# A change to a kernel

A Trainium2 kernel in raw Bass. Each change is traced through the code before it is run; then its result is given, and at the end why.

## The inputs

From the reference program:

~~~python
kernel_name = 'mk_hybrid_d2_jaxref_r8_49b8dd'
~~~

The reference program's inputs, by name, type and shape:

~~~text
L0_attn_a_x: float32 [4, 256, 256]
L0_attn_a_Wq: float32 [256, 256]
L0_attn_a_Wk: float32 [256, 256]
L0_attn_a_Wv: float32 [256, 256]
L0_attn_a_Wg: float32 [256, 256]
L0_attn_a_Wp: float32 [256, 256]
L0_attn_b_norm_scale: float32 [256]
L0_attn_b_conv_w: float32 [256, 1, 4]
L0_attn_b_conv_b: float32 [256]
L0_attn_b_in_proj_w: float32 [768, 256]
L0_attn_b_dt_bias: float32 [256]
L0_attn_b_head_mix: float32 [16, 16]
L0_attn_b_out_proj_w: float32 [256, 256]
L0_ffn_w_gate: float32 [256, 8]
L0_ffn_w1: float32 [8, 256, 512]
L0_ffn_w3: float32 [8, 256, 512]
L0_ffn_w2: float32 [8, 512, 256]
L1_attn_a_W_qkv: float32 [768, 256]
L1_attn_a_b_qkv: float32 [768]
L1_attn_a_W_out: float32 [256, 256]
L1_attn_a_b_out: float32 [256]
L1_attn_b_Wq: float32 [256, 2048]
L1_attn_b_Wk: float32 [256, 2048]
L1_attn_b_Wv: float32 [256, 2048]
L1_attn_b_Wa: float32 [256, 2048]
L1_attn_b_ba: float32 [2048]
L1_attn_b_Wb: float32 [256, 16]
L1_attn_b_bb: float32 [16]
L1_attn_b_Wg: float32 [256, 2048]
L1_attn_b_Wo: float32 [2048, 256]
L1_attn_b_qconv_w: float32 [2048, 4]
L1_attn_b_qconv_b: float32 [2048]
L1_attn_b_kconv_w: float32 [2048, 4]
L1_attn_b_kconv_b: float32 [2048]
L1_attn_b_vconv_w: float32 [2048, 4]
L1_attn_b_vconv_b: float32 [2048]
L1_attn_b_ln_g: float32 [128]
L1_attn_b_ln_b: float32 [128]
L1_ffn_w_ln1: float32 [256]
L1_ffn_wq: float32 [256, 256]
L1_ffn_bq: float32 [256]
L1_ffn_wk: float32 [256, 256]
L1_ffn_bk: float32 [256]
L1_ffn_wv: float32 [256, 256]
L1_ffn_bv: float32 [256]
L1_ffn_wo: float32 [256, 256]
L1_ffn_w_ln2: float32 [256]
L1_ffn_w_router: float32 [256, 8]
L1_ffn_w_gate_e: float32 [8, 256, 176]
L1_ffn_w_up_e: float32 [8, 256, 176]
L1_ffn_w_down_e: float32 [8, 176, 256]
L1_ffn_w_sh_gate: float32 [256, 704]
L1_ffn_w_sh_up: float32 [256, 704]
L1_ffn_w_sh_down: float32 [704, 256]
L1_ffn_w_sh_eg: float32 [256, 1]
~~~

## The kernel

This version passes the check below. Parts that the changes do not touch are left out, as marked.

~~~python
import numpy as np
import concourse.bass as bass
from concourse import mybir
from contextlib import ExitStack
FP32 = mybir.dt.float32
PART = mybir.dt.float32r
BF16 = mybir.dt.bfloat16
ALU = mybir.AluOpType
ACT = mybir.ActivationFunctionType
AX = mybir.AxisListType
P = 128
B, T, D = 4, 256, 256
# ... lines 13 to 24 left out
        self.engine, self.sem, self.count, self.base = engine, sem, 0, 0
# ... lines 26 to 29 left out
class Core:
    def __init__(self, nc, ctx, args):
# ... lines 32 to 38 left out
        self.ident = sb("ident", [P, P])
        self.PS = ctx.enter_context(nc.psum_tensor("PS", [P, 8, NB], FP32))
# ... lines 41 to 63 left out
        I = EXPERT
# ... lines 65 to 74 left out
        self.core, self.nc, self.name = core, core.nc, name
# ... lines 76 to 89 left out
def setup(core):
    nc, s = core.nc, Stage(core, "setup")
    x_in, filled = s.sem("x_in"), s.sem("filled")
    with nc.Block() as block:
# ... lines 94 to 98 left out
        def _(pool):
# ... lines 100 to 104 left out
            nc.gpsimd.memset(core.ident[:], 0.0).then_inc(filled, 1)
            pool.wait_ge(filled, 4)
            nc.gpsimd.affine_select(out=core.ident[:], in_=core.ident[:], compare_op=ALU.not_equal,
# ... lines 108 to 120 left out
class Norm:
    def __init__(self, core, s, layer=True, rms_eps=None, weight=None, hidden=None, scratch=None):
        self.core, self.layer, self.rms_eps, self.weight = core, layer, rms_eps, weight
        self.src = core.X if layer else core.XN
        self.H = core.XN[:] if hidden is None else hidden
        self.use = 1 if layer and rms_eps is not None else 0
# ... lines 127 to 153 left out
        nc, mv, XT, PS = self.core.nc, self.mv, self.core.XT, self.core.PS
# ... lines 155 to 200 left out
        nc, mv, XT, PS = self.core.nc, self.mv, self.core.XT, self.core.PS
# ... lines 202 to 229 left out
    def tensor(self, pe):
        nc, PS = self.core.nc, self.core.PS
        for i in range(16):
            nc.tensor.transpose(PS[:, 4, 0:P], self.core.ident[:], self.core.ident[:])
        for q in range(2):
            h = self.half(q)
            for i in range(h.start, h.stop):
# ... lines 237 to 240 left out
                for k in range(KD):
                    last = nc.tensor.transpose(PS[:, 2 * k + q, (i - h.start) * P:(i - h.start + 1) * P],
                                               self.H[:, i, k * P:(k + 1) * P], self.core.ident[:])
# ... lines 244 to 251 left out
    nc, a, X, XT, PS = core.nc, core.a, core.X, core.XT, core.PS
# ... lines 253 to 383 left out
def moe(core, a="L0_ffn_"):
    nc, args, X, XN, XT, PS = core.nc, core.a, core.X, core.XN, core.XT, core.PS
    EW = core.EW
    I = EXPERT
# ... lines 388 to 401 left out
    before = s.sb("before", [P, P], BF16)
# ... lines 403 to 437 left out
    with nc.Block() as block:
# ... lines 439 to 483 left out
        def _(pe):
# ... lines 485 to 503 left out
            def turn(t):
# ... lines 505 to 508 left out
                for k in range(KD):
                    last = nc.tensor.transpose(PS[:, 0, k * P:(k + 1) * P], XS[:, t, k * P:(k + 1) * P], core.ident[:])
# ... lines 511 to 528 left out
            def turn_hidden(t):
# ... lines 530 to 532 left out
                for k in range(MI):
                    last = nc.tensor.transpose(PS[:, 1, k * P:(k + 1) * P], H[:, t % 2, k * P:(k + 1) * P], core.ident[:])
# ... lines 535 to 656 left out
def conv_scan(core):
    nc, a, X, XN, XT, PS = core.nc, core.a, core.X, core.XN, core.XT, core.PS
# ... lines 659 to 700 left out
    with nc.Block() as block:
# ... lines 702 to 735 left out
        def _(dve):
# ... lines 737 to 757 left out
            c.then(nc.vector.tensor_reduce(IM[:], core.ident[:].rearrange("p (h d) -> p d h", d=HD), AX.X, ALU.add))
# ... lines 759 to 886 left out
def softmax_attention(core, q, k, v, bq, bk, bv, wo, bo, rope, swapped, dst, **norm_args):
    nc, XT, PS = core.nc, core.XT, core.PS
# ... lines 889 to 939 left out
    with nc.Block() as block:
# ... lines 941 to 966 left out
        def _(pool):
# ... lines 968 to 971 left out
            nc.gpsimd.tensor_copy(IB[:], core.ident[:]).then_inc(consts, 1)
# ... lines 973 to 990 left out
        def _(pe):
# ... lines 992 to 1037 left out
            def turn(g, r):
# ... lines 1039 to 1046 left out
                for i in range(4):
                    last = nc.tensor.transpose(PS[:, 4 + r % 2, i * P:(i + 1) * P],
                                               PR[:, u % (2 * ROWS), i * P:(i + 1) * P], core.ident[:])
# ... lines 1050 to 1068 left out
            def back(i):
# ... lines 1070 to 1072 left out
                for j in range(4):
                    last = nc.tensor.transpose(PS[:, 7, j * P:(j + 1) * P], OC[:, j * P:(j + 1) * P], core.ident[:])
                last.then_inc(back_mm, 1)
            def columns(i):
                pe.wait_ge(on_d, i + 1)
                for kk in range(KD):
                    last = nc.tensor.transpose(PS[:, 7, kk * P:(kk + 1) * P],
                                               ON[:].rearrange("p h d -> p (h d)")[:, kk * P:(kk + 1) * P], core.ident[:])
# ... lines 1081 to 1117 left out
        def _(act):
# ... lines 1119 to 1121 left out
            nc.scalar.activation(warm[:], core.ident[:, 0:1], ACT.Exp)
# ... lines 1123 to 1164 left out
        def _(dve):
            norm.vector(dve)
            c = Chain(dve, chain_v)
            c.then(nc.vector.tensor_reduce(HALF[:], core.ident[:].rearrange("p (r e d) -> p e r d", e=2, d=HD), AX.XY,
# ... lines 1169 to 1244 left out
def routed_ffn(core):
    nc, a, X, XN, XT, PS = core.nc, core.a, core.X, core.XN, core.XT, core.PS
    I, SH = 176, 704
# ... lines 1248 to 1275 left out
    g_in, r_mm, log_d, sub_d, exp_d, chain_v, route_d, wt_mm, wt_d, wt_out, res_d = (s.sem(n) for n in (
        "g_in", "r_mm", "log_d", "sub_d", "exp_d", "chain_v", "route_d", "wt_mm", "wt_d", "wt_out", "res_d"))
# ... lines 1278 to 1311 left out
    with nc.Block() as block:
        @block.sync
        def _(sp):
# ... lines 1315 to 1325 left out
            sp.wait_ge(wt_d, 1)
# ... lines 1327 to 1360 left out
        def _(pe):
# ... lines 1362 to 1370 left out
            nc.tensor.transpose(PS[0:NT * R, 6, 0:P], weight[:].rearrange("p i r -> p (i r)"),
                                core.ident[:]).then_inc(wt_mm, 1)
            pe.wait_ge(wt_d, 1)
# ... lines 1374 to 1412 left out
            for i in range(NT):
                pe.wait_ge(yt_ev, KD * (i // 4 + 1))
                for k in range(KD):
                    last = nc.tensor.transpose(PS[:, 4 + i // 2, (i % 2) * D + k * P:(i % 2) * D + (k + 1) * P],
                                               YT[:, k, i * P:(i + 1) * P], core.ident[:])
# ... lines 1418 to 1420 left out
        def _(act):
# ... lines 1422 to 1431 left out
            nc.scalar.copy(WT[:], PS[0:NT * R, 6, 0:P]).then_inc(wt_d, 1)
# ... lines 1433 to 1506 left out
def delta_attention(core):
    nc, a, X, XN, XT, PS = core.nc, core.a, core.X, core.XN, core.XT, core.PS
# ... lines 1509 to 1517 left out
    NR = 4
# ... lines 1519 to 1532 left out
    S = sb("S", [P, BH, HD])
# ... lines 1534 to 1589 left out
    with nc.Block() as block:
# ... lines 1591 to 1651 left out
        def _(dve):
# ... lines 1653 to 1660 left out
            nc.vector.tensor_scalar(CEN[:], core.ident[:], -1.0 / HD, None, ALU.add)
# ... lines 1662 to 1666 left out
            nc.vector.tensor_reduce(SAME[:], core.ident[:].rearrange("p (k b s) -> p b k s", b=B, s=C), AX.XY, ALU.add)
            nc.vector.tensor_reduce(SAMEH[:], core.ident[:].rearrange("p (k b s) -> p b k s", b=2 * B, s=HC), AX.XY, ALU.add)
# ... lines 1669 to 1673 left out
    each = {"p_mm": 4 * H, "ev_d": 3 * H, "tap0": 2 * H, "tap_v": H, "tap_c": 6 * H, "conv_d": 3 * H, "act_d": 3 * H, "raw_d": H, "a_d": 1,
            "k_d": H, "gr_mm": 4, "gr_d": 4, "st_mm": NO * NS, "st_dv": NO * NS // 2, "st_da": NO * NS // 2, "f_mm": NO * NS,
            "f_d": NO * NS, "ds_d": NO, "dd_d": NC, "mk_d": NC, "mq_d": NC, "fp_d": NO * (NI - 1), "wdec_d": NO * (NI - 1), "kt_mm": NO * NR,
            "kr_d": NO * NR, "w_d": NC, "base_d": NC, "q_d": NC, "o_d": NC, "wt_mm": NR * NO, "wt_d": NR * NO,
            "kc_d": NO, "ch_mm": NO, "ch_d": NO, "cn_mm": 2 * NO, "cn_d": 2 * NO, "gh_d": NO, "gn_d": NO * NI, "wh_d": NC, "ht_mm": NC, "nh_d": NC,
            "res_mm": NC, "res_d": NC, "nw_mm": NO * HOPS, "nw_d": NO * HOPS, "nat_d": NO,
            "rest_mm": NO * (NI - 1), "up_mm": NO * NR, "sdec_d": NO, "sadd_d": NO * NR, "gate_mm": H, "gate_d": H, "cen_mm": NW,
# ... lines 1681 to 1684 left out
    (p_mm, ev_d, tap0, tap_v, tap_c, conv_d, act_d, raw_d, a_d, k_d, gr_mm, gr_d,
     st_mm, st_dv, st_da, f_mm, f_d, ds_d, dd_d, mk_d, mq_d, fp_d, wdec_d, kt_mm, kr_d,
     w_d, base_d, q_d, o_d, wt_mm, wt_d, kc_d, ch_mm, ch_d, cn_mm, cn_d, gh_d, gn_d, wh_d, ht_mm, nh_d,
# ... lines 1688 to 1697 left out
    beside = lambda o, jj: (range(NR) if jj == 1 else (), range(GATED[jj - 1] if jj else 0, GATED[jj]) if o else ())
# ... lines 1699 to 1704 left out
    with nc.Block() as block:
# ... lines 1706 to 1917 left out
        def _(pe):
# ... lines 1919 to 1943 left out
            def state_t(n, o, g):
# ... lines 1945 to 1947 left out
                for i in range(SB_):
                    last = nc.tensor.transpose(PS[:, 6 + g % 2, i * P:(i + 1) * P], S[:, SB_ * g + i, :], core.ident[:])
# ... lines 1950 to 1959 left out
            def key_rows(n, o, r):
                if r >= 2:
                    pe.wait_ge(kr_d, n * NO * NR + NR * o + r - 1)
                for i in range(4):
                    h = 4 * r + i
                    last = nc.tensor.transpose(PS[:, 6 + r % 2, i * P:(i + 1) * P],
                                               KQ[:, 0, o, B * h:B * (h + 1), :], core.ident[:])
                last.then_inc(kt_mm, 1)
            def turn(n, o, r):
                if r >= 2:
                    pe.wait_ge(wt_d, n * NR * NO + NR * o + r - 1)
                for i in range(4):
                    h = 4 * r + i
                    last = nc.tensor.transpose(PS[:, 6 + r % 2, i * P:(i + 1) * P], W[:, B * h:B * h + B, :], core.ident[:])
                last.then_inc(wt_mm, 1)
            def key_products(n, o):
                z = base_of(n)
                pe.wait_ge(gr_d, z["gr_d"] + 4)
                if o:
                    pe.wait_ge(sadd_d, z["sadd_d"] + NR * o)
# ... lines 1980 to 2005 left out
            def first_half(n, ci):
# ... lines 2007 to 2009 left out
                for g in range(2):
                    last = nc.tensor.transpose(PS[:, 7, g * P:(g + 1) * P], WH4[:, g * P:(g + 1) * P], core.ident[:])
# ... lines 2012 to 2023 left out
            def hop(n, o, jj, s):
# ... lines 2025 to 2028 left out
                for i in range(4):
                    last = nc.tensor.transpose(PS[:, 6, i * P:(i + 1) * P], WNS[:, s, i * P:(i + 1) * P], core.ident[:])
# ... lines 2031 to 2040 left out
            def update(n, o, r):
                z = base_of(n)
                pe.wait_ge(wt_d, z["wt_d"] + NR * o + r + 1)
                if r == 0:
                    pe.wait_ge(res_d, z["res_d"] + NI * (o + 1))
                else:
                    pe.wait_ge(sadd_d, z["sadd_d"] + NR * o + r)
# ... lines 2048 to 2064 left out
            def centre(n, g):
                z = base_of(n)
                if g == 0:
                    pe.wait_ge(o_d, z["o_d"] + NC)
                    pe.wait_ge(base_d, z["base_d"] + NC)
                    pe.wait_ge(wt_d, z["wt_d"] + NR * NO)
# ... lines 2071 to 2082 left out
            def spread(n, g):
                z = base_of(n)
                pe.wait_ge(root_d, z["root_d"] + g + 1)
                for i in range(NB // P):
                    at = g * NB // P + i
                    last = nc.tensor.matmul(PS[:, 5, i * P:(i + 1) * P], RT[:, at:at + 1].broadcast_to([P, P]),
                                            core.ident[:], start=True, stop=True)
# ... lines 2090 to 2092 left out
                pe.wait_ge(out_d, z["out_d"] + h // 2 + 1)
                if h == 0:
                    pe.wait_ge(wo_in, z["wo_in"] + 16)
                for i in range(2):
                    last = nc.tensor.matmul(PS[:, 7 * i, 0:D], VF[:, h * B * BT + i * P:h * B * BT + (i + 1) * P],
                                            WO[:, h, :], start=(h == 0), stop=(h == H - 1))
                last.then_inc(yo_mm, 1)
            def heads_and_norm(n):
                if n:
                    if n < NBLK:
                        update(n - 1, NO - 1, 0)
                    centre(n - 1, 0)
                    if n < NBLK:
                        update(n - 1, NO - 1, 1)
                    variance(n - 1, 0)
                    if n < NBLK:
                        update(n - 1, NO - 1, 2)
                        update(n - 1, NO - 1, 3)
                    spread(n - 1, 0)
                for k in range(1, H // 2 + 1):
                    if n and k < NW:
                        centre(n - 1, k)
                    if n < NBLK:
                        head(n, 2 * k - 2)
                    if n and k < NW:
                        variance(n - 1, k)
                    if n:
                        project(n - 1, 2 * k - 2)
                        project(n - 1, 2 * k - 1)
                    if n < NBLK:
                        head(n, 2 * k - 1)
                    if n and k < NW:
                        spread(n - 1, k)
            for n in range(NBLK):
                z = base_of(n)
                heads_and_norm(n)
                pe.wait_ge(ev_d, z["ev_d"] + 3 * H)
                pe.wait_ge(act_d, z["act_d"] + 3 * H)
                pe.wait_ge(raw_d, z["raw_d"] + H)
                pe.wait_ge(k_d, z["k_d"] + H)
                gram(0)
                if n:
                    pe.wait_ge(y_d, z["y_d"])
                for g in range(NS + 1):
                    if g < NS:
                        state_t(n, 0, g)
                    if g >= 1:
                        columns(n, 0, g - 1)
                gram(1)
                for o in range(NO):
                    key_products(n, o)
                    cross_products(n, o, range(1))
                    for jj in range(NI):
                        ci = o * NI + jj
                        rows, gates = beside(o, jj)
                        first_half(n, ci)
                        if jj == 0:
                            pe.wait_ge(res_d, z["res_d"] + ci + 1)
                            pe.wait_ge(cn_d, z["cn_d"] + 2 * o + 1)
                            cross_products(n, o, range(1, HOPS))
                            pe.wait_ge(cn_d, z["cn_d"] + 2 * o + 2)
                        elif jj < NI - 1:
                            pe.wait_ge(res_d, z["res_d"] + ci + 1)
                            for k in range(4):
                                nc.tensor.matmul(PS[:, 1 + k, 0:4 * QU], ZB[:, 0:P], ZB[:], start=True, stop=False)
                            for x in range(jj):
                                hop(n, o, jj, x)
                        else:
                            for h in gates[:2]:
                                gate(n, h)
                            gates = gates[2:]
                        pe.wait_ge(w_d, z["w_d"] + ci + 1)
                        if jj + 1 < NI:
                            hop(n, o, jj, jj)
                            pe.wait_ge(nw_d, z["nw_d"] + HOPS * o + hop_no(jj, jj) + 1)
                        for r in rows:
                            key_rows(n, o, r)
                        if rows:
                            pe.wait_ge(kr_d, z["kr_d"] + NR * (o + 1))
                        for h in gates:
# ... lines 2173 to 2178 stand in the diff
                    if o + 1 < NO:
# ... lines 2180 to 2185 stand in the diff
                                    pe.wait_ge(q_d, z["q_d"] + NI * (o + 1))
                                    pe.wait_ge(o_d, z["o_d"] + NI * (o + 1))
                                for g in range(4 * r - 4, 4 * r):
                                    state_t(n, o + 1, g)
                                    if g >= 1:
                                        columns(n, o + 1, g - 1)
                        columns(n, o + 1, NS - 1)
            heads_and_norm(NBLK)
        @block.scalar
        def _(act):
            def evacuate(n, h):
                r, z = h % 2, base_of(n)
                for i in range(3):
                    act.wait_ge(p_mm, z["p_mm"] + 4 * h + i + 1)
                    if h >= 2:
                        act.wait_ge(conv_d, z["conv_d"] + 3 * (h - 2) + i + 1)
                    if i < 2:
                        if h >= 2:
                            act.wait_ge(act_d, z["act_d"] + 3 * (h - 2) + i + 1)
                        nc.scalar.activation(TMP[:, r, i], PS[:, 1 + i, 0:B * WIN].rearrange("p (b t) -> p b t", b=B)[:, :, TAPS - 1:],
                                             ACT.Identity, bias=CB[:, i, h:h + 1], scale=CW[:, i, h, TAPS - 1:TAPS]).then_inc(tap0, 1)
                    nc.scalar.copy(RAW[:, r, i].rearrange("p b t -> p (b t)"), PS[:, 1 + i, 0:B * WIN]).then_inc(ev_d, 1)
                act.wait_ge(p_mm, z["p_mm"] + 4 * h + 4)
                if n:
                    act.wait_ge(var_mm, z["var_mm"] - NW + h // 2 + 1)
                nc.scalar.activation(A[:, B * h:B * h + B].rearrange("p b t -> p (b t)"), PS[:, 4, 0:B * BT],
                                     ACT.Identity, bias=CB[:, 3, h:h + 1]).then_inc(raw_d, 1)
            def silus(n, h):
                z = base_of(n)
                at = slice(B * h, B * h + B)
                if n and h == 0:
                    act.wait_ge(up_mm, z["up_mm"])
                if n:
                    act.wait_ge(out_d, z["out_d"] - NW + h // 2 + 1)
                for i, out in enumerate((KQ[:, 1, :, at, :], KQ[:, 0, :, at, :], V[:, at, :])):
                    act.wait_ge(conv_d, z["conv_d"] + 3 * h + i + 1)
                    x = TMP[:, h % 2, i]
                    if i < 2:
                        x = x.rearrange("p b (o t) -> p o b t", o=NO)
                    elif n:
                        act.wait_ge(yo_mm, z["yo_mm"] - H + h + 1)
                    nc.scalar.activation(out, x, ACT.Silu).then_inc(act_d, 1)
            def square(n, g):
                z = base_of(n)
                act.wait_ge(cen_mm, z["cen_mm"] + g + 1)
                if g == 0:
                    act.wait_ge(fp_d, z["fp_d"] + NO * (NI - 1))
                nc.scalar.activation(AF[:, g * NB:(g + 1) * NB], PS[:, 6, :], ACT.Square, scale=float(HD) ** -0.5).then_inc(sq_d, 1)
                nc.scalar.activation(VF[:, g * NB:(g + 1) * NB], PS[:, 6, :], ACT.Copy, scale=LN[:, 0:1]).then_inc(scaled_d, 1)
            def heads_and_norm(n):
                if n:
                    answer(n - 1, NC - 1)
                    square(n - 1, 0)
                for k in range(1, H // 2 + 1):
                    if n and k < NW:
                        square(n - 1, k)
                    if n < NBLK:
                        evacuate(n, 2 * k - 2)
                        if k > 1:
                            silus(n, 2 * k - 3)
                        evacuate(n, 2 * k - 1)
                        silus(n, 2 * k - 2)
                if n < NBLK:
                    silus(n, H - 1)
                if n:
                    act.wait_ge(yo_mm, H * n)
                    for i in range(2):
                        nc.scalar.copy(YB[:, i], PS[:, 7 * i, 0:D]).then_inc(y_d, 1)
            def state_copy(n, o, g):
                z = base_of(n)
                act.wait_ge(st_mm, z["st_mm"] + NS * o + g + 1)
                if g >= 3:
                    act.wait_ge(f_mm, z["f_mm"] + NS * o + g - 2)
                nc.scalar.copy(TR[:, g % 3, :], PS[:, 6 + g % 2, :]).then_inc(st_da, 1)
            def f_copy(n, o, g):
                act.wait_ge(f_mm, n * NO * NS + NS * o + g + 1)
                nc.scalar.copy(F[:, SB_ * g:SB_ * (g + 1)].rearrange("p n q t -> p (n q t)"),
                               PS[:, 5 * (g % 2), 0:SB_ * 2 * OC]).then_inc(f_d, 1)
            def keys_apart(n, o, x):
                if x == 0 and not o:
# ... lines 2266 to 2291 left out
            def key_rows(n, o, r):
                act.wait_ge(kt_mm, n * NO * NR + NR * o + r + 1)
# ... lines 2294 to 2298 left out
            def turn(n, o, r):
                act.wait_ge(wt_mm, n * NR * NO + NR * o + r + 1)
                nc.scalar.copy(WT(o)[:, 4 * r:4 * r + 4, :].rearrange("p h v -> p (h v)"),
                               PS[:, 6 + r % 2, :]).then_inc(wt_d, 1)
# ... lines 2303 to 2316 left out
            for n in range(NBLK):
# ... lines 2318 to 2322 left out
                for o in range(NO):
# ... lines 2324 to 2355 left out
                    for r in range(NR):
# ... lines 2357 to 2362 left out
        def _(dve):
# ... lines 2364 to 2487 left out
            def add_update(n, o, r):
                dve.wait_ge(up_mm, n * NO * NR + NR * o + r + 1)
# ... lines 2490 to 2526 left out
            for n in range(NBLK):
# ... lines 2528 to 2535 left out
                for o in range(NO):
# ... lines 2537 to 2540 left out
                    if o + 1 < NO:
                        dve.wait_ge(sdec_d, z["sdec_d"] + o + 1)
                        for r in range(NR + 1):
                            if r < NR:
# ... lines 2545 to 2572 left out
        core = Core(nc, ctx, args)
# ... lines 2574 to 2645 left out
~~~

## The check

Each version is built for the chip and then run in the instruction-level simulator with its race detector on. The run must end, and the outputs must be finite and agree with the reference within bounds. A version can fail by a data race, a semaphore race, a deadlock, NaN or inf, wrong values, a read of memory that it has not written, or a refusal by the build. The simulator fills memory that was never written with NaN and refuses most reads of bytes that still belong to an earlier tile.

## Change 1, to the kernel above

~~~diff
--- before.py
+++ after.py
@@ -2173,6 +2173,9 @@
                             gate(n, h)
                         if o:
                             pe.wait_ge(gate_d, z["gate_d"] + GATED[jj])
+                    if not o:
+                        for x in range(20):
+                            nc.tensor.transpose(PS[:, 6, 0:P], core.ident[:], core.ident[:])
                     pe.wait_ge(wdec_d, z["wdec_d"] + rests(o, NI - 1))
                     for r in range(NR):
                         turn(n, o, r)
@@ -2180,6 +2183,9 @@
                         for r in range(NR + 1):
                             if r < NR:
                                 update(n, o, r)
+                            if r == 0:
+                                for x in range(20):
+                                    nc.tensor.transpose(PS[:, 6, 0:P], core.ident[:], core.ident[:])
                             if r >= 1:
                                 pe.wait_ge(sadd_d, z["sadd_d"] + NR * o + r)
                                 if r == 1:
~~~

### Trace

1. The diff, hunk by hunk.
 - Hunk 1, PE queue: when `o == 0`, after the `jj` loop and before `pe.wait_ge(wdec_d, ...)`, 20 transposes of `core.ident` into `PS[:, 6, 0:P]`. No wait and no increment.
 - Hunk 2, PE queue, inside `if o + 1 < NO:`: after `update(n, o, 0)`, 20 more transposes into `PS[:, 6, 0:P]`. No wait and no increment.

2. Operand legality. `nc.tensor.transpose(PS[:, 6, 0:P], core.ident[:], core.ident[:])` has a 128x128 FP32 output, 512 bytes inside one 2 KiB bank, with SBUF inputs. The passing `Norm.tensor` has the same shape on bank 4, and `ident` is filled in `setup`. The form is legal; the open matter is who still uses bank 6.

3. Hunk 1: is bank 6 free at `o == 0`? Printed PE writers of bank 6 in the `jj` loop are `hop` (`PS[:, 6, ...]`) and `key_rows` (`PS[:, 6 + r % 2, ...]`). `first_half` transposes into bank 7.
 At `jj = 0` the hop is followed by `pe.wait_ge(nw_d, ... hop_no(jj, jj) + 1)`. At `jj = 1`, `key_rows` for r = 0..3 fills banks 6, 7, 6, 7, and then `pe.wait_ge(kr_d, z["kr_d"] + NR * (o + 1))` demands all four ACT evacuations. Middle trips again end in the `nw_d` wait for their last hop.
 At `jj = NI - 1` no hop is issued, and `gates` is empty, because `beside` gives `()` when `o` is 0. The bodies of `cross_products` and the rest of `first_half` are left out. On the printed lines the last bank 6 contents have been taken before hunk 1 runs.

4. After hunk 1 comes `turn(n, 0, 0)`, also into bank 6. Both are TensorE writes, and the Trainium skill states that matmuls start and complete in program order, so PSUM writes land in issue order. Turn 0 overwrites columns 0 to 127. Hunk 1 closes as far as printed.

5. Hunk 2: what does bank 6 hold there? The loop `for r in range(NR): turn(n, o, r)` with `NR = 4`, at n = 0, o = 0:
 - r = 0: bank 6, no `wt_d` wait.
 - r = 1: bank 7, no `wt_d` wait.
 - r = 2: waits `wt_d >= 1`, then writes bank 6.
 - r = 3: waits `wt_d >= 2`, then writes bank 7.
 ACT drains each with `act.wait_ge(wt_mm, ... + r + 1)` and `nc.scalar.copy(WT(o)[...], PS[:, 6 + r % 2, :]).then_inc(wt_d, 1)`. The copy of r = 2 reads the whole of bank 6 and brings `wt_d` to 3.

6. What has PE waited for when hunk 2 starts? `update(n, o, 0)` opens with `pe.wait_ge(wt_d, z["wt_d"] + NR * o + r + 1)`, which for o = 0, r = 0 is 1. PE already holds 2 from turn 3. Value 3, the evacuation of turn 2 from bank 6, is not asked for.
 Does `pe.wait_ge(res_d, z["res_d"] + NI * (o + 1))` imply it? `res_d` counts one residual per chunk, `NC` per block `n`, and is awaited for chunk `ci` inside the `jj` loop while `jj < NI - 1`. Its producer lines are left out, and no printed line places its last increment behind ACT's turn 2 copy. The matmuls of `update(n, o, 0)` need only the first four heads of `WT`.

7. Does the old code have a later guard that hunk 2 skips? The next old bank 6 write is `state_t(n, o + 1, 0)`, in the trip r = 1, after `sadd_d` and the r == 1 waits on `q_d` and `o_d` at `NI * (o + 1)`. Those come after the added transposes, which run in trip r = 0, so whatever they order does not protect hunk 2. The next `wt_d` wait that would reach 3 is in `update(n, o, 2)`, later still.

8. Consequence. With `wt_d` at 2, ACT may be copying turn 2 out of bank 6 while PE writes identity into columns 0:128 of the same bank, all four quadrants. The Trainium skill's PSUM page says that two engines on the same bank and quadrant at once collide and are not arbitrated. If PE wins altogether, head 8's transposed slice in `WT` becomes identity, which would also be a wrong state update. ACT and PE are unordered on these accesses, so the race comes first.

9. Other places. No semaphore count changes, so waits and increments still match; no deadlock or semaphore race arises from the diff. Hunk 2 runs only for `o + 1 < NO`; the code's use of `o + 1` states shows `NO` above 1. After hunk 2, a later bank 6 writer is again PE and lands in order.

10. Weighing. Hunk 1 closes on the printed `nw_d` and `kr_d` waits. Hunk 2 writes bank 6 with only `wt_d >= 2` established, while its reader completes at `wt_d = 3`. The one escape would be an unseen ordering through `res_d`. The forecast is a data race between the added PE transposes and ACT's `turn` copy for r = 2; wrong values rank behind it.

Verdict before the run: it fails with a data race (chance of passing: 10 in 100).

### Result

The version failed with a data race.

~~~text
PsumBankConflict: PSUM bank conflict (core 0): PE WRITE(PS) and the earlier Activation READ(PS) both use PSUM bank 6, partitions 0-31, and nothing orders them: the earlier instruction is Activation instruction #963 and engine PE is only synchronized with Activation instructions through #962.
Prior Instruction I-20938 : ACT TensorCopy wait:S[stage_sem29]>=3 out=[dt.float32@KQ_delta9_set+1024:[[8192, 128], [1, 512]]] in=[dt.float32@PS_set+3072:[[4096, 128], [1, 512]]]  update:S[stage_sem30]++1
Current Instruction I-13955 :  PE Matmult out=[dt.float32@PS_set+3072:[[4096, 128], [1, 128]]] in=[dt.float32@ident_set:[[128, 128], [1, 128]], dt.float32@ident_set:[[128, 128], [1, 128]]] start_tensor_calc=True stop_tensor_calc=True is_transpose=True tile_size=(128, 128) tile_position=(0, 0) 
~~~

## Trying a fix

Steps 5 and 6 found it. The ACT read of `PS_set+3072` with `wait:S[stage_sem29]>=3` is `turn`'s r = 2 copy from bank 6; `stage_sem30` is `wt_d`. The PE Matmult is hunk 2's transpose. It needs `wt_d` at `NR * o + 3` above the base.

~~~diff
--- before.py
+++ after.py
@@ -2185,4 +2185,5 @@
                                 update(n, o, r)
                             if r == 0:
+                                pe.wait_ge(wt_d, z["wt_d"] + NR * o + 3)
                                 for x in range(20):
                                     nc.tensor.transpose(PS[:, 6, 0:P], core.ident[:], core.ident[:])
~~~

The wait puts hunk 2 behind ACT's last bank 6 copy. All four turns and `update(n, o, 0)` are already issued, and no count changes. ACT would deadlock only if its left-out loop needed a later PE increment before copying turn 2, which is unlikely. The fourth copy's later `wt_d` increment follows the counted ones on ACT, so it is safe. A small risk remains that an unseen bank 6 reader shows next. Chance of passing: 92 in 100.

The patched version passed the check.

The run confirms that a wait for the third `wt_d` count before hunk 2 closes the race and brings no deadlock in the simulator; the patched version was not run on a chip. The patch cures the fault and keeps both bursts. It gives up the overlap of PE's burst, and of what follows it, with ACT's r = 2 copy. The forecast's view of deadlock was a guess at ACT's left-out loop. Hunk 1 was not tested alone.

## Why change 1 failed

The deciding rule is in the Trainium skill's PSUM page: two engines on one bank and quadrant at once collide without arbitration, so a PE write needs an ordering behind ACT's read of that bank. By that page, if the two overlap on a chip, the run ends with a collision error and the colliding read mostly returns wrong data. Before the change, the next printed bank 6 writer was `state_t(n, o + 1, 0)`, after the `sadd_d`, `q_d` and `o_d` waits. The kernel without the change passes, so something that PE awaits by then must order it; which wait does is not shown, because ACT's loop and the producers are left out.

The trace in hindsight. Steps 5 and 6 hold and decided it.

Step 6's claim that `update(n, o, 0)` needs "only the first four heads" rested on left-out matmul lines, and its `res_d` doubt on left-out producers. The message settles that nothing in `update(n, o, 0)` orders the third copy. Step 3 closed hunk 1 only as far as printed; the patched version keeps that burst and passes, which settles it for the simulator. Step 7 did not say what protects `state_t`, although the printed `wt_d` waits reach only 2 there.

To carry over. When a PE write is inserted into a PSUM bank between existing phases, find the last evacuation of that bank on the quadrants the write touches, and check that the write is ordered behind it. PE may await that evacuation's own count or be ordered through another wait; the smaller count that the neighbouring matmuls need does not by itself give that order.
